# A change to a kernel

A Trainium2 kernel in raw Bass. Each change is traced through the code before it is run; then its result is given, and at the end why.

## The inputs

From the reference program:

~~~python
kernel_name = 'mk_metaformer_d1_conv_nhwc1024_r4_0f139f'
~~~

The reference program's inputs, by name, type and shape:

~~~text
x: float32 [8, 16, 16, 256]
L0_conv_Wq: float32 [256, 256]
L0_conv_bq: float32 [256]
L0_conv_Wk: float32 [256, 256]
L0_conv_bk: float32 [256]
L0_conv_Wv: float32 [256, 256]
L0_conv_bv: float32 [256]
L0_conv_Wo: float32 [256, 256]
L0_conv_bo: float32 [256]
L0_conv_sigma: float32 [1]
L0_ffn_wg: float32 [256, 8]
L0_ffn_w1: float32 [8, 256, 1024]
L0_ffn_w2: float32 [8, 1024, 256]
~~~

## The kernel

This version passes the check below. Parts that the changes do not touch are left out, as marked.

~~~python
import numpy as np
from contextlib import ExitStack
import concourse.bass as bass
from concourse import mybir
B, HH, WW, D = 8, 16, 16, 256
TB = HH * WW
N = B * TB
P = 128
DC = D // P
NT = N // P
E, F = 8, 1024
CAP = N // E
FC = F // P
EPS_C, EPS_T = 1e-6, 1e-5
COL_TOK, COL_GATE, COL_NMR, COL_RSTD = D, D + 1, D + 2, D + 3
RW = D + 4
NOWHERE = 2 * N
OFF = -1e30
# ... lines 19 to 43 stand in the diff
def wait(eng, sem, value):
    if isinstance(value, int) and value <= 0:
        return
    eng.wait_ge(sem, value)
class Chain:
    def __init__(self, eng, sem, start, steps):
        self.eng, self.sem, self.start, self.steps, self.n = eng, sem, start, steps, 0
    def mark(self, instruction):
        instruction.then_inc(self.sem, 1)
        self.n += 1
    def done(self, instruction=None):
        if instruction is not None:
            self.mark(instruction)
# ... lines 57 to 64 stand in the diff
        def sb(name, shape, dt=f32):
            return ctx.enter_context(nc.sbuf_tensor(name, shape, dt))
        def bank(name):
# ... lines 68 to 84 stand in the diff
        wg_sb = sb("wg_sb", [P, DC, E])
        sigma_sb = sb("sigma_sb", [P, 1])
        decay = sb("decay", [P, 2])
        mask_row, mask_col = sb("mask_row", [P, P]), sb("mask_col", [P, 2 * TB])
        a_sb = sb("a_sb", [P, DC, D])
        woT = sb("woT", [P, DC, D])
        mT = sb("mT", [P, DC, D])
# ... lines 92 to 98 stand in the diff
        xn = sb("xn", [P, 2, D])
        xb = [sb(f"xb{j}", [P, 2, D]) for j in range(2)]
        xT = [sb(f"xT{j}", [P, DC, TB]) for j in range(2)]
        qT = [sb(f"qT{j}", [P, DC, TB]) for j in range(2)]
        v_sb = sb("v_sb", [P, 2, D])
# ... lines 104 to 109 left out
        row = [sb(f"row{j}", [P, 2, RW]) for j in range(2)]
# ... lines 111 to 114 left out
        lmax, shifted, lexp = sb("lmax", [P, 2]), sb("shifted", [P, 2, E]), sb("lexp", [P, 2, E])
        ranked, rmax = sb("ranked", [P, 2, E]), sb("rmax", [P, 2])
        chosen = sb("chosen", [P, 2, E], bf16)
        both = sb("both", [P, E], bf16)
        before = [sb(f"before{j}", [P, E], bf16) for j in range(2)]
        gsum = sb("gsum", [P, 2])
# ... lines 121 to 132 stand in the diff
        def halves(j):
            return banks[j][:, :].rearrange("p (a b) -> p a b", a=2)
# ... lines 135 to 147 stand in the diff
        y_sent = [sem(f"y_sent{j}") for j in range(2)]
        slots_empty, empty_ready = sem("slots_empty"), sem("empty_ready")
        tables = sem("tables")
        setup_step = sem("setup_step")
        fold_a, fold_wo, fold_m, fold_b = sem("fold_a"), sem("fold_wo"), sem("fold_m"), sem("fold_b")
        a_ready, wo_ready, m_ready, b_ready = sem("a_ready"), sem("wo_ready"), sem("m_ready"), sem("b_ready")
        var_ready, rstd_ready, nmr_ready = sem("var_ready"), sem("rstd_ready"), sem("nmr_ready")
        xn_ready, xb_ready = sem("xn_ready"), sem("xb_ready")
        xT_made, xT_ready = sem("xT_made"), sem("xT_ready")
# ... lines 157 to 161 left out
        o_made, x2_ready = sem("o_made"), sem("x2_ready")
        var2_ready, rstd2_ready, xn2_ready = sem("var2_ready"), sem("rstd2_ready"), sem("xn2_ready")
        x2T_made, x2T_ready = sem("x2T_made"), sem("x2T_ready")
        logit_made, shifted_ready, lexp_ready = sem("logit_made"), sem("shifted_ready"), sem("lexp_ready")
# ... lines 166 to 174 stand in the diff
        block = ctx.enter_context(nc.Block())
        x_view = x.rearrange("b h w d -> (b h w) d").rearrange("(t p) d -> p t d", p=P)
        out_rows = out.rearrange("b h w d -> (b h w) d")
        out_view = out_rows.rearrange("(t p) d -> p t d", p=P)
        slots_view = slots.rearrange("(t p) r -> p t r", p=P)
        w1_view = w1.rearrange("e (c p) f -> e p c f", p=P)
        w2_view = w2.rearrange("e (c p) d -> e p c d", p=P)
        def matrix(w):
            return w.rearrange("(c p) d -> p c d", p=P)
        def pairs(eng, first, last, body):
            assert (last - first) % 2 == 1
            with eng.Fori(0, (last - first + 1) // 2) as turn:
                for step in range(2):
                    n = first + step
                    body(turn + n // 2, n % 2)
        def peeled(n, body, **how):
# ... lines 191 to 224 stand in the diff
            pool.wait_ge(token_ready, 1)
            nc.gpsimd.memset(empty[:, COL_TOK:COL_TOK + 1].bitcast(i32), NOWHERE).then_inc(empty_ready, 1)
            for g, (a, b) in enumerate(((0, 4), (4, NT))):
# ... lines 228 to 234 stand in the diff
                    nc.gpsimd.indirect_dma_start(
                        slots, bass.IndirectOffsetOnAxis(ap=slot[j][:, t:t + 1].bitcast(u32), axis=0),
# ... lines 237 to 253 stand in the diff
            for j in range(2):
                pool.wait_ge(x2_stored[j], 16 * (B // 2))
            def scatter_y(k, j):
                wait_apart(pool, y_ready[j], k + 1, pool_passed)
                for c in range(2):
# ... lines 259 to 265 stand in the diff
            for d in range(DC):
# ... lines 267 to 279 stand in the diff
            step.then_inc(fold_b, 1)
            def transpose_x(k, j):
                i = 2 * k + j
                pe.wait_ge(xn_ready, i + 1)
                wait(pe, xT_ready, i)
# ... lines 285 to 287 left out
                step.then_inc(xT_made, 1)
            def query(k, j):
                i = 2 * k + j
                pe.wait_ge(xT_ready, i + 1)
                wait(pe, q_ready, 2 * i)
# ... lines 293 to 296 left out
            def batch(k, j, before_it=True, next_one=True):
# ... lines 298 to 300 left out
                wait(pe, top_ready, i)
# ... lines 302 to 305 left out
                wait(pe, v_ready, i)
# ... lines 307 to 317 left out
                wait(pe, pT_ready, i)
# ... lines 319 to 322 left out
                if before_it:
                    logits(i - 1)
                pe.wait_ge(pT_ready, i + 1)
                pe.wait_ge(v_ready, i + 1)
                wait(pe, x2_ready, i)
# ... lines 328 to 346 stand in the diff
                step.then_inc(logit_made, 1)
            def counts(i, j):
                pe.wait_ge(chosen_ready, i + 1)
                nc.tensor.matmul(ps_count[:, 0, :], upper[:, :], chosen[:, 0, :], start=True, stop=False)
                nc.tensor.matmul(ps_count[:, 0, :], ones[:, :], before[j][:, :], start=False, stop=True)
                nc.tensor.matmul(ps_count[:, 1, :], upper[:, :], chosen[:, 1, :], start=True, stop=False)
                nc.tensor.matmul(ps_count[:, 1, :], ones[:, :], chosen[:, 0, :], start=False, stop=False)
                nc.tensor.matmul(ps_count[:, 1, :], ones[:, :], before[j][:, :], start=False, stop=True).then_inc(count_made, 1)
            peeled(0, transpose_x)
            pe.wait_ge(wo_ready, 1)
            for d in range(DC):
                for m in range(DC):
                    step = nc.tensor.matmul(ps_v[:, d, :], wv_sb[:, m, d * P:(d + 1) * P], woT[:, m, :], start=m == 0, stop=m == DC - 1)
            step.then_inc(fold_m, 1)
            for m in range(DC):
                step = nc.tensor.matmul(banks[5][:, 0:D], bv_wide[:, m, :], woT[:, m, :], start=m == 0, stop=m == DC - 1)
            step.then_inc(fold_b, 1)
            pe.wait_ge(a_ready, 1)
            peeled(0, query)
            pe.wait_ge(m_ready, 1)
            pe.wait_ge(b_ready, 1)
            peeled(0, batch, before_it=False)
            pairs(pe, 1, B - 2, batch)
            peeled(B - 1, batch, next_one=False)
            transpose_x2(B - 1)
            logits(B - 1)
            counts(B - 1, (B - 1) % 2)
# ... lines 374 to 403 stand in the diff
                if two_on:
                    gather_T(k + 1, j)
                expert_out(k, j)
            peeled(0, gather_T)
            peeled(1, gather_T)
# ... lines 409 to 427 stand in the diff
            nc.scalar.activation(woT[:, :, :], ps_s, ACT.Copy).then_inc(wo_ready, 1)
# ... lines 429 to 434 stand in the diff
                for d in range(DC):
# ... lines 436 to 441 stand in the diff
                    nc.scalar.activation(e_row[:, t, :], s_row[:, t, :], ACT.Exp, bias=ntop[:, 2 + t:3 + t], accum_out=esum[:, 2 + t:3 + t]).then_inc(e_ready, 1)
                if before_it:
                    transposed_x2(i - 1)
                act.wait_ge(v_made, i + 1)
                wait(act, o_made, i)
                nc.scalar.activation(v_sb[:, :, :], ps_v, ACT.Copy).then_inc(v_ready, 1)
# ... lines 448 to 450 left out
                nc.scalar.activation(pT[:, :, :], ps_pT, ACT.Copy).then_inc(pT_ready, 1)
                if before_it:
# ... lines 453 to 483 stand in the diff
            pairs(act, 0, E - 3, expert)
            peeled(E - 2, expert, two_on=False)
        @block.vector
        def _(dve):
            setup = Chain(dve, setup_step, 0, None)
# ... lines 489 to 492 left out
            def first_norm(a, b):
                for i in range(a, b):
                    if i % 4 == 0:
                        dve.wait_ge(x_in[i // 4], 16)
                    setup.mark(nc.vector.bn_stats(stats[:, i, :], x_sb[:, i, :]))
                setup.done()
                for i in range(a, b):
                    setup.mark(nc.vector.bn_aggr(mean_var[:, i, :], stats[:, i, :]))
                setup.done()
                nc.vector.tensor_scalar(var_eps[:, a:b], mean_var[:, a:b, 1], EPS_C, None, ALU.add).then_inc(var_ready, 1)
            def first_norm_offsets(g, a, b):
# ... lines 504 to 538 stand in the diff
            first_norm(4, NT)
            first_norm_offsets(1, 4, NT)
            dve.wait_ge(nmr_ready, 2)
            def maxima(k, j):
                i = 2 * k + j
                chain = Chain(dve, attn_step, 8 * i, 5)
# ... lines 545 to 553 left out
                nc.vector.tensor_scalar(ntop[:, :], top[:, :], -1.0, None, ALU.mult).then_inc(top_ready, 1)
            def probabilities(k, j):
                i = 2 * k + j
                chain = Chain(dve, attn_step, 8 * i + 4, 3)
                dve.wait_ge(e_ready, 4 * i + 4)
                chain.done(nc.vector.reciprocal(einv[:, :], esum[:, :]))
                wait(dve, pT_made, i)
# ... lines 561 to 563 left out
                own = [prob[:, t, t * P:(t + 1) * P] for t in range(2)]
                nc.vector.scalar_tensor_tensor(own[0], e_row[:, 0, :], einv[:, 2:3], own[0], ALU.mult, ALU.add).then_inc(attn_step, 1)
                nc.vector.scalar_tensor_tensor(own[1], e_row[:, 1, :], einv[:, 3:4], own[1], ALU.mult, ALU.add).then_inc(prob_ready, 1)
            def residual(k, j):
                i = 2 * k + j
# ... lines 569 to 576 stand in the diff
                    chain.mark(nc.vector.bn_stats(stats2[:, t, :], row[j][:, t, 0:D]))
                chain.done()
                dve.sem_inc(dve_passed, 1)
                for t in range(2):
                    chain.mark(nc.vector.bn_aggr(mean_var2[:, t, :], stats2[:, t, :]))
                chain.done()
                nc.vector.tensor_scalar(var_eps2[:, :], mean_var2[:, :, 1], EPS_T, None, ALU.add).then_inc(var2_ready, 1)
            def normalised(k, j):
                i = 2 * k + j
# ... lines 586 to 592 stand in the diff
                step.then_inc(xn2_ready, 1)
            def wide(a):
# ... lines 595 to 613 stand in the diff
                chain = Chain(dve, place_step, 6 * i, 6)
                dve.wait_ge(lexp_ready, i + 1)
                chain.mark(nc.vector.tensor_reduce(gsum[:, :], lexp[:, :, :], axis=AX.X, op=ALU.add))
                dve.wait_ge(count_made, i + 1)
# ... lines 618 to 621 left out
                chain.done(nc.vector.scalar_tensor_tensor(place[:, :], rmax[:, :], -float(CAP), loc[:, :], ALU.mult, ALU.add))
                nc.vector.scalar_tensor_tensor(slot[j][:, :], place[:, :], float(CAP * E - 1), over[:, :], ALU.add, ALU.add).then_inc(slot_ready, 1)
                chain.close()
            def batch(k, j, before_it=True, next_one=True):
# ... lines 626 to 633 stand in the diff
                if next_one:
                    transposed_x(*((k, 1) if j == 0 else (k + 1, 0)))
                probabilities(k, j)
# ... lines 637 to 651 stand in the diff
                                                   sl[:, bass.ds(r, 1), COL_NMR:COL_NMR + 1], ALU.mult, ALU.add)
# ... lines 653 to 659 stand in the diff
                    r = 4 * k + 2 * j + t
# ... lines 661 to 675 stand in the diff
    import concourse.bacc as bacc
# ... lines 677 to 684 stand in the diff
    slots = nc.dram_tensor("slots", [N, RW], mybir.dt.float32, kind="Internal").ap()
    out = nc.dram_tensor("out_0", [B, HH, WW, D], mybir.dt.float32, kind="ExternalOutput").ap()
    build(nc, *args, slots, out)
    r = run_bass_kernel_spmd(nc, [arrays], core_ids=[0])
    return r.results[0]["out_0"]
~~~

## The check

Each version is built for the chip and then run in the instruction-level simulator with its race detector on. The run must end, and the outputs must be finite and agree with the reference within bounds. A version can fail by a data race, a semaphore race, a deadlock, NaN or inf, wrong values, a read of memory that it has not written, or a refusal by the build. The simulator fills memory that was never written with NaN and refuses most reads of bytes that still belong to an earlier tile.

## Change 1, to the kernel above

~~~diff
--- before.py
+++ after.py
@@ -19,25 +19,18 @@
 def shape_constants():
     p = np.arange(P)
     k = np.arange(P)
+    kk = np.arange(TB)
     same_row = (p[:, None] // WW) == (k[None, :] // WW)
-    dist_row = np.where(same_row, (p[:, None] % WW - k[None, :] % WW) ** 2, 0).astype(np.float32)
-    off_row = np.where(same_row, 0.0, OFF).astype(np.float32)
-    kk = np.arange(TB)
-    dist_col, off_col = [], []
-    for t in range(TB // P):
-        q = t * P + p
-        same_col = (q[:, None] % WW) == (kk[None, :] % WW)
-        dist_col.append(np.where(same_col, (q[:, None] // WW - kk[None, :] // WW) ** 2, 0))
-        off_col.append(np.where(same_col, 0.0, OFF))
-    dist_col = np.concatenate(dist_col, 1).astype(np.float32)
-    off_col = np.concatenate(off_col, 1).astype(np.float32)
+    dist_row = np.where(same_row, (p[:, None] % WW - k[None, :] % WW) ** 2, 0)
+    same_col = (p[:, None] % WW) == (kk[None, :] % WW)
+    dist_col = [np.where(same_col, ((t * P + p[:, None]) // WW - kk[None, :] // WW) ** 2, 0) for t in range(TB // P)]
+    upper = k[:, None] <= k[None, :]
+    rank = np.tile(E - np.arange(E), (P, 2))
+    table = np.concatenate([upper, dist_row, ~same_row, *dist_col, ~same_col, rank], 1).astype(np.float16)
     ident = np.eye(P, dtype=np.float32)
-    upper = (k[:, None] <= k[None, :]).astype(np.float32)
-    rank = np.tile(E - np.arange(E), (P, 2)).astype(np.float32)
-    f = np.concatenate([ident, upper, dist_row, off_row, dist_col, off_col, rank], 1)
     token = (np.arange(NT)[None, :] * P + p[:, None]).astype(np.int32)
-    return np.ascontiguousarray(f), np.ascontiguousarray(token)
-CONST_W = 4 * P + 4 * TB + 2 * E
+    return np.ascontiguousarray(table), ident, np.ascontiguousarray(token)
+TABLE_W = 3 * P + 3 * TB + 2 * E
 def wait_apart(eng, sem, value, passed):
     wait(eng, sem, value)
     eng.sem_inc(passed, 1)
@@ -57,8 +50,8 @@
         self.eng.wait_ge(self.sem, self.start + self.n)
     def close(self):
         assert self.n == self.steps, (self.n, self.steps)
-def build(nc, x, Wq, bq, Wk, bk, Wv, bv, Wo, bo, sigma, wg, w1, w2, consts, tokens, slots, out):
-    f32, bf16, i32, u32 = mybir.dt.float32, mybir.dt.bfloat16, mybir.dt.int32, mybir.dt.uint32
+def build(nc, x, Wq, bq, Wk, bk, Wv, bv, Wo, bo, sigma, wg, w1, w2, tables_in, eye, tokens, slots, out):
+    f32, f32r, f16, bf16, i32, u32 = mybir.dt.float32, mybir.dt.float32r, mybir.dt.float16, mybir.dt.bfloat16, mybir.dt.int32, mybir.dt.uint32
     ALU, ACT, AX = mybir.AluOpType, mybir.ActivationFunctionType, mybir.AxisListType
     ctx = ExitStack()
     with ctx:
@@ -68,17 +61,17 @@
             return ctx.enter_context(nc.psum_tensor(name, [P, 512], f32))
         def sem(name):
             return ctx.enter_context(nc.semaphore(name))
-        const = sb("const", [P, CONST_W])
-        ident = const[:, 0:P]
-        upper_f = const[:, P:2 * P]
-        dist_row, off_row = const[:, 2 * P:3 * P], const[:, 3 * P:4 * P]
-        c0 = 4 * P
-        dist_col, off_col = const[:, c0:c0 + 2 * TB], const[:, c0 + 2 * TB:c0 + 4 * TB]
-        rank = const[:, c0 + 4 * TB:c0 + 4 * TB + 2 * E]
+        table = sb("table", [P, TABLE_W], f16)
+        upper_in, dist_row, far_row = (table[:, n * P:(n + 1) * P] for n in range(3))
+        dist_col, far_col = table[:, 3 * P:3 * P + 2 * TB], table[:, 3 * P + 2 * TB:3 * P + 3 * TB]
+        rank = table[:, 3 * P + 3 * TB:TABLE_W].rearrange("p (a b) -> p a b", a=2)
+        ident_sb = sb("ident", [P, P])
+        ident = ident_sb[:, :]
         token = sb("token", [P, NT], i32)
         upper = sb("upper", [P, P], bf16)
         ones = sb("ones", [P, P], bf16)
-        wq_sb, wk_sb, wv_sb, wo_sb = (sb(n, [P, DC, D]) for n in ("wq_sb", "wk_sb", "wv_sb", "wo_sb"))
+        w1_in_sb, w2_in_sb = sb("w1_in_sb", [P, DC, F]), sb("w2_in_sb", [P, FC, D])
+        wq_sb, wk_sb, wv_sb, wo_sb = (w2_in_sb[:, DC * n:DC * (n + 1), :] for n in range(4))
         bq_sb, bv_sb = sb("bq_sb", [P, DC]), sb("bv_sb", [P, DC])
         bv_wide = sb("bv_wide", [P, DC, P])
         bo_sb = sb("bo_sb", [P, D])
@@ -92,7 +85,9 @@
         qbias = sb("qbias", [P, DC])
         obias = sb("obias", [P, D])
         minus_half = sb("minus_half", [P, NT])
-        x_sb = sb("x_sb", [P, NT, D])
+        sl_sb = sb("sl", [P, NT * RW])
+        sl = sl_sb[:, :].rearrange("p (t r) -> p t r", t=NT)
+        x_sb = sl_sb[:, 0:NT * D].rearrange("p (t d) -> p t d", t=NT)
         stats = sb("stats", [P, NT, 6])
         mean_var = sb("mean_var", [P, NT, 2])
         var_eps, rstd, nmr = sb("var_eps", [P, NT]), sb("rstd", [P, NT]), sb("nmr", [P, NT])
@@ -121,12 +116,11 @@
         counted, loc, over, place = sb("counted", [P, 2, E]), sb("loc", [P, 2]), sb("over", [P, 2]), sb("place", [P, 2])
         slot = [sb(f"slot{j}", [P, 2], i32) for j in range(2)]
         empty = sb("empty", [P, RW])
-        sl = sb("sl", [P, NT, RW])
         xs = [sb(f"xs{j}", [P, 2, D]) for j in range(2)]
-        xgT = [sb(f"xgT{j}", [P, DC, CAP]) for j in range(2)]
-        w1_sb = [sb(f"w1_sb{j}", [P, DC, F]) for j in range(2)]
-        w2_sb = [sb(f"w2_sb{j}", [P, FC, D]) for j in range(2)]
-        hT = [sb(f"hT{j}", [P, FC, CAP]) for j in range(2)]
+        xg_high, xg_low = ([sb(f"xg_{n}{j}", [P, DC, CAP], f32r) for j in range(2)] for n in ("high", "low"))
+        w1_high, w1_low = ([sb(f"w1_{n}{j}", [P, DC, F], f32r) for j in range(2)] for n in ("high", "low"))
+        w2_high, w2_low = ([sb(f"w2_{n}{j}", [P, FC, D], f32r) for j in range(2)] for n in ("high", "low"))
+        h_high, h_low = ([sb(f"h_{n}{j}", [P, FC, CAP], f32r) for j in range(2)] for n in ("high", "low"))
         y = [sb(f"y{j}", [P, 2, D]) for j in range(2)]
         goal = [sb(f"goal{j}", [P, 2], i32) for j in range(2)]
         banks = [bank(f"bank{j}") for j in range(8)]
@@ -135,13 +129,14 @@
         ps_xT, ps_q, ps_s, ps_v, ps_pT, ps_o, ps_x2T = (halves(j) for j in range(7))
         ps_logit = banks[7][:, 0:2 * E].rearrange("p (a b) -> p a b", a=2)
         ps_count = banks[7][:, 2 * E:4 * E].rearrange("p (a b) -> p a b", a=2)
-        ps_h = [halves(0), halves(1)]
+        ps_h = [halves(n) for n in range(FC // 2)]
         ps_gT = halves(6)
         ps_y = [halves(4), halves(5)]
-        const_in, weights_in, small_in = sem("const_in"), sem("weights_in"), sem("small_in")
+        const_in, eye_in, weights_in, small_in = sem("const_in"), sem("eye_in"), sem("weights_in"), sem("small_in")
         x_in = [sem(f"x_in{j}") for j in range(4)]
-        w1_in = [sem(f"w1_in{j}") for j in range(2)]
-        w2_in = [sem(f"w2_in{j}") for j in range(2)]
+        w1_in, w2_in = sem("w1_in"), sem("w2_in")
+        w1_high_ready, w1_split, w2_high_ready, w2_split = (sem(n) for n in ("w1_high_ready", "w1_split", "w2_high_ready", "w2_split"))
+        row_free, y_free = sem("row_free"), sem("y_free")
         slots_in = [sem(f"slots_in{j}") for j in range(2)]
         x2_stored = [sem(f"x2_stored{j}") for j in range(2)]
         row_sent = [sem(f"row_sent{j}") for j in range(2)]
@@ -166,9 +161,9 @@
         chosen_ready, count_made, slot_ready = sem("chosen_ready"), sem("count_made"), sem("slot_ready")
         token_ready = sem("token_ready")
         attn_step, norm_step = sem("attn_step"), sem("norm_step")
-        choose_step, place_step = sem("choose_step"), sem("place_step")
+        choose_step, place_step, total_step = sem("choose_step"), sem("place_step"), sem("total_step")
         xs_ready, gT_made, gT_ready = sem("xs_ready"), sem("gT_made"), sem("gT_ready")
-        h_made, h_ready = sem("h_made"), sem("h_ready")
+        xg_split, h_made, h_high_ready, h_split = sem("xg_split"), sem("h_made"), sem("h_high_ready"), sem("h_split")
         y_made, y_ready = sem("y_made"), [sem(f"y_ready{j}") for j in range(2)]
         goal_ready = sem("goal_ready")
         pool_passed, dve_passed = sem("pool_passed"), sem("dve_passed")
@@ -191,34 +186,54 @@
             body(n // 2, n % 2, **how)
         @block.sync
         def _(sp):
-            for g in range(4):
+            sp.dma_start(x_sb[:, 0:4, :], x_view[:, 0:4, :]).then_inc(x_in[0], 16)
+            sp.dma_start(wk_sb, matrix(Wk)).then_inc(weights_in, 16)
+            sp.dma_start(wv_sb, matrix(Wv)).then_inc(weights_in, 16)
+            for g in range(1, 4):
                 sp.dma_start(x_sb[:, 4 * g:4 * g + 4, :], x_view[:, 4 * g:4 * g + 4, :]).then_inc(x_in[g], 16)
+            sp.sem_inc(row_free, 2)
+            sp.wait_ge(xT_made, 1)
             sp.wait_ge(empty_ready, 1)
             sp.dma_start(slots_view, empty[:, None, :].to_broadcast([P, NT, RW])).then_inc(slots_empty, 16)
-            for e in range(2):
-                sp.dma_start(w1_sb[e][:, :, :], w1_view[e]).then_inc(w1_in[e], 16)
-                sp.dma_start(w2_sb[e][:, :, :], w2_view[e]).then_inc(w2_in[e], 16)
+            sp.dma_start(w1_in_sb[:, :, :], w1_view[0]).then_inc(w1_in, 16)
+            sp.wait_ge(fold_m, 1)
+            sp.dma_start(w2_in_sb[:, :, :], w2_view[0]).then_inc(w2_in, 16)
             def store_x2(k, j):
                 sp.wait_ge(x2_ready, 2 * k + j + 1)
                 sp.dma_start(out_view[:, bass.ds(4 * k + 2 * j, 2), :], row[j][:, :, 0:D]).then_inc(x2_stored[j], 16)
-            pairs(sp, 0, B - 1, store_x2)
-            for j in range(2):
-                sp.wait_ge(row_sent[j], 32 * (B // 2))
+                sp.wait_ge(x2_stored[j], 16 * (k + 1))
+                sp.wait_ge(row_sent[j], 32 * (k + 1))
+                sp.sem_inc(row_free, 1)
+            peeled(0, store_x2)
+            sp.wait_ge(w1_split, 1)
+            sp.dma_start(w1_in_sb[:, :, :], w1_view[1]).then_inc(w1_in, 16)
+            sp.wait_ge(w2_split, 1)
+            sp.dma_start(w2_in_sb[:, :, :], w2_view[1]).then_inc(w2_in, 16)
+            pairs(sp, 1, B - 2, store_x2)
+            peeled(B - 1, store_x2)
             def load_slots(k, j):
                 wait(sp, slots_in[j], 16 * k)
                 sp.dma_start(sl[:, bass.ds(4 * k + 2 * j, 2), :], slots_view[:, bass.ds(4 * k + 2 * j, 2), :]).then_inc(slots_in[j], 16)
             peeled(0, load_slots)
             peeled(1, load_slots)
+            sp.wait_ge(w1_split, 2)
+            sp.dma_start(w1_in_sb[:, :, :], w1_view[2]).then_inc(w1_in, 16)
             pairs(sp, 2, E - 1, load_slots)
-            def load_weights(k, j):
-                sp.wait_ge(h_made, (FC // 2) * (2 * k + j - 1))
-                sp.dma_start(w1_sb[j][:, :, :], w1_view[2 * k + j]).then_inc(w1_in[j], 16)
-                sp.wait_ge(y_made, 2 * k + j - 1)
-                sp.dma_start(w2_sb[j][:, :, :], w2_view[2 * k + j]).then_inc(w2_in[j], 16)
-            pairs(sp, 2, E - 1, load_weights)
+            sp.sem_inc(y_free, 2)
+            def load_weights(k, j, w1_too=True):
+                e = 2 * k + j
+                sp.wait_ge(w2_split, e)
+                sp.dma_start(w2_in_sb[:, :, :], w2_view[e]).then_inc(w2_in, 16)
+                if w1_too:
+                    sp.wait_ge(w1_split, e + 1)
+                    sp.dma_start(w1_in_sb[:, :, :], w1_view[e + 1]).then_inc(w1_in, 16)
+                sp.wait_ge(y_sent[j], 32 * k)
+                sp.sem_inc(y_free, 1)
+            pairs(sp, 2, E - 3, load_weights)
+            peeled(E - 2, load_weights)
+            peeled(E - 1, load_weights, w1_too=False)
             for j in range(2):
                 sp.wait_ge(y_sent[j], 32 * (E // 2))
-                sp.wait_ge(x2_stored[j], 16 * (B // 2))
         @block.gpsimd
         def _(pool):
             nc.gpsimd.memset(empty[:, :], 0.0).then_inc(token_ready, 1)
@@ -228,7 +243,6 @@
                 pool.wait_ge(var_ready, g + 1)
                 nc.gpsimd.tensor_tensor(rstd[:, a:b], var_eps[:, a:b], minus_half[:, a:b], ALU.pow).then_inc(rstd_ready, 1)
             pool.wait_ge(b_ready, 1)
-            pool.wait_ge(slots_empty, 16)
             def scatter_rows(k, j):
                 wait_apart(pool, slot_ready, 2 * k + j + 1, pool_passed)
                 for t in range(2):
@@ -237,17 +251,21 @@
                         row[j][:, t, :], None, bounds_check=N - 1, oob_is_err=False).then_inc(row_sent[j], 16)
             def batch(k, j, before_it=True):
                 i = 2 * k + j
-                wait(pool, x2_ready, i - 1)
                 nc.gpsimd.tensor_tensor(xb[j][:, :, :], x_sb[:, bass.ds(4 * k + 2 * j, 2), :],
                                         obias[:, None, :].to_broadcast([P, 2, D]), ALU.add).then_inc(xb_ready, 1)
-                if before_it:
-                    if j == 1:
-                        scatter_rows(k, 0)
-                    else:
-                        scatter_rows(k - 1, 1)
                 pool.wait_ge(var2_ready, i + 1)
                 nc.gpsimd.tensor_tensor(row[j][:, :, COL_RSTD], var_eps2[:, :], minus_half[:, 0:2], ALU.pow).then_inc(rstd2_ready, 1)
+                if before_it:
+                    scatter_rows(*((k, 0) if j == 1 else (k - 1, 1)))
+            def split_w2(n, j):
+                pool.wait_ge(w2_high_ready, n + 1)
+                for part in range(2):
+                    half = slice(part * FC // 2, (part + 1) * FC // 2)
+                    step = nc.gpsimd.tensor_tensor(w2_low[j][:, half, :], w2_in_sb[:, half, :], w2_high[j][:, half, :].bitcast(f32), ALU.subtract)
+                step.then_inc(w2_split, 1)
             peeled(0, batch, before_it=False)
+            split_w2(0, 0)
+            pool.wait_ge(slots_empty, 16)
             pairs(pool, 1, B - 2, batch)
             peeled(B - 1, batch)
             scatter_rows(B // 2 - 1, 1)
@@ -259,7 +277,12 @@
                     nc.gpsimd.indirect_dma_start(
                         out_rows, bass.IndirectOffsetOnAxis(ap=goal[j][:, c:c + 1].bitcast(u32), axis=0),
                         y[j][:, c, :], None, bounds_check=N - 1, oob_is_err=False).then_inc(y_sent[j], 16)
-            pairs(pool, 0, E - 1, scatter_y)
+            def expert(k, j):
+                split_w2(2 * k + j + 1, 1 - j)
+                scatter_y(k, j)
+            pairs(pool, 0, E - 3, expert)
+            peeled(E - 2, expert)
+            peeled(E - 1, scatter_y)
         @block.tensor
         def _(pe):
             pe.wait_ge(weights_in, 64)
@@ -267,13 +290,12 @@
                 for c in range(DC):
                     step = nc.tensor.matmul(ps_q[:, d, :], wq_sb[:, c, d * P:(d + 1) * P], wk_sb[:, c, :], start=c == 0, stop=c == DC - 1)
             step.then_inc(fold_a, 1)
-            pe.wait_ge(const_in, 32)
+            pe.wait_ge(eye_in, 16)
             for c in range(DC):
                 for m in range(DC):
                     step = nc.tensor.transpose(ps_s[:, m, c * P:(c + 1) * P], wo_sb[:, c, m * P:(m + 1) * P], ident)
             step.then_inc(fold_wo, 1)
             pe.wait_ge(small_in, 80)
-            pe.wait_ge(tables, 1)
             for d in range(DC):
                 for c in range(DC):
                     step = nc.tensor.matmul(banks[7][:, 4 * E + d:4 * E + d + 1], wk_sb[:, c, d * P:(d + 1) * P], bq_sb[:, c:c + 1], start=c == 0, stop=c == DC - 1)
@@ -328,19 +350,17 @@
                 for t in range(2):
                     for c in range(2):
                         step = nc.tensor.matmul(ps_o[:, t, :], pT[:, c, t * P:(t + 1) * P], v_sb[:, c, :], start=c == 0, stop=c == 1)
+                    if t == 0 and before_it:
+                        counts(i - 1, 1 - j)
                 step.then_inc(o_made, 1)
-                if before_it:
-                    counts(i - 1, 1 - j)
             def transpose_x2(i):
                 pe.wait_ge(xn2_ready, i + 1)
-                wait(pe, x2T_ready, i)
                 for t in range(2):
                     for c in range(DC):
                         step = nc.tensor.transpose(ps_x2T[:, c, t * P:(t + 1) * P], xn2[:, t, c * P:(c + 1) * P], ident)
                 step.then_inc(x2T_made, 1)
             def logits(i):
                 pe.wait_ge(x2T_ready, i + 1)
-                wait(pe, slot_ready, i)
                 for t in range(2):
                     for c in range(DC):
                         step = nc.tensor.matmul(ps_logit[:, t, :], x2T[:, c, t * P:(t + 1) * P], wg_sb[:, c, :], start=c == 0, stop=c == DC - 1)
@@ -374,30 +394,37 @@
             def gather_T(k, j):
                 e = 2 * k + j
                 pe.wait_ge(xs_ready, e + 1)
-                wait(pe, gT_ready, e)
+                wait(pe, xg_split, e)
                 for t in range(2):
                     for c in range(DC):
                         step = nc.tensor.transpose(ps_gT[:, c, t * P:(t + 1) * P], xs[j][:, t, c * P:(c + 1) * P], ident)
                 step.then_inc(gT_made, 1)
+            def three_passes(out_ap, stationary, moving, start, stop):
+                (a_high, a_low), (b_high, b_low) = stationary, moving
+                nc.tensor.matmul(out_ap, a_high, b_high, start=start, stop=False)
+                nc.tensor.matmul(out_ap, a_high, b_low, start=False, stop=False)
+                return nc.tensor.matmul(out_ap, a_low, b_high, start=False, stop=stop)
             def hidden(k, j):
                 e = 2 * k + j
-                pe.wait_ge(w1_in[j], 16 * (k + 1))
-                pe.wait_ge(gT_ready, e + 1)
+                pe.wait_ge(w1_split, e + 1)
+                pe.wait_ge(xg_split, e + 1)
                 for q in range(FC // 2):
-                    wait(pe, h_ready, (FC // 2) * e + q - 1)
+                    wait(pe, h_split, (FC // 2) * (e - 1) + q + 1)
                     for u in range(2):
-                        f = 2 * q + u
+                        f = slice((2 * q + u) * P, (2 * q + u + 1) * P)
                         for c in range(DC):
-                            step = nc.tensor.matmul(ps_h[q % 2][:, u, :], w1_sb[j][:, c, f * P:(f + 1) * P], xgT[j][:, c, :], start=c == 0, stop=c == DC - 1)
+                            step = three_passes(ps_h[q][:, u, :], (w1_high[j][:, c, f], w1_low[j][:, c, f]),
+                                                (xg_high[j][:, c, :], xg_low[j][:, c, :]), c == 0, c == DC - 1)
                     step.then_inc(h_made, 1)
             def expert_out(k, j):
                 e = 2 * k + j
-                pe.wait_ge(w2_in[j], 16 * (k + 1))
-                pe.wait_ge(h_ready, (FC // 2) * (e + 1))
-                wait(pe, y_ready[j], k)
-                for t in range(2):
+                pe.wait_ge(w2_split, e + 1)
+                pe.wait_ge(h_split, (FC // 2) * (e + 1))
+                for t in range(2):
+                    own = slice(t * P, (t + 1) * P)
                     for f in range(FC):
-                        step = nc.tensor.matmul(ps_y[j][:, t, :], hT[j][:, f, t * P:(t + 1) * P], w2_sb[j][:, f, :], start=f == 0, stop=f == FC - 1)
+                        step = three_passes(ps_y[j][:, t, :], (h_high[j][:, f, own], h_low[j][:, f, own]),
+                                            (w2_high[j][:, f, :], w2_low[j][:, f, :]), f == 0, f == FC - 1)
                 step.then_inc(y_made, 1)
             def expert(k, j, two_on=True):
                 hidden(*((k, 1) if j == 0 else (k + 1, 0)))
@@ -409,19 +436,31 @@
             peeled(0, hidden)
             pairs(pe, 0, E - 3, expert)
             peeled(E - 2, expert, two_on=False)
+            pe.wait_ge(y_ready[1], E // 2 - 1)
             peeled(E - 1, expert_out)
         @block.scalar
         def _(act):
-            for dst, src in ((wq_sb, Wq), (wk_sb, Wk), (wo_sb, Wo), (wv_sb, Wv)):
-                act.dma_start(dst[:, :, :], matrix(src)).then_inc(weights_in, 16)
-            act.dma_start(const[:, :], consts).then_inc(const_in, 16)
-            act.dma_start(token[:, :], tokens).then_inc(const_in, 16)
+            act.dma_start(wq_sb, matrix(Wq)).then_inc(weights_in, 16)
+            act.dma_start(ident_sb[:, :], eye).then_inc(eye_in, 16)
+            act.dma_start(wo_sb, matrix(Wo)).then_inc(weights_in, 16)
             with nc.allow_non_contiguous_dma(reason="bias columns of 128"):
                 act.dma_start(bq_sb[:, :], bq.rearrange("(c p) -> p c", p=P)).then_inc(small_in, 16)
                 act.dma_start(bv_sb[:, :], bv.rearrange("(c p) -> p c", p=P)).then_inc(small_in, 16)
             act.dma_start(sigma_sb[:, :], sigma[None, :].to_broadcast([P, 1])).then_inc(small_in, 16)
             act.dma_start(bo_sb[:, :], bo[None, :].to_broadcast([P, D])).then_inc(small_in, 16)
             act.dma_start(wg_sb[:, :, :], wg.rearrange("(c p) e -> p c e", p=P)).then_inc(small_in, 16)
+            act.dma_start(table[:, :], tables_in).then_inc(const_in, 16)
+            act.dma_start(token[:, :], tokens).then_inc(const_in, 16)
+            def normalised_x(k, j):
+                i = 2 * k + j
+                wait(act, xT_made, i)
+                for t in range(2):
+                    r = 4 * k + 2 * j + t
+                    step = nc.scalar.activation(xn[:, t, :], x_sb[:, bass.ds(r, 1), :], ACT.Identity,
+                                                scale=rstd[:, bass.ds(r, 1)], bias=nmr[:, bass.ds(r, 1)])
+                step.then_inc(xn_ready, 1)
+            act.wait_ge(nmr_ready, 1)
+            peeled(0, normalised_x)
             act.wait_ge(fold_a, 1)
             nc.scalar.activation(a_sb[:, :, :], ps_q, ACT.Copy).then_inc(a_ready, 1)
             act.wait_ge(fold_wo, 1)
@@ -429,6 +468,7 @@
             act.wait_ge(fold_m, 1)
             nc.scalar.activation(mT[:, :, :], ps_v, ACT.Copy).then_inc(m_ready, 1)
             act.wait_ge(b_ready, 1)
+            act.wait_ge(nmr_ready, 2)
             def query(k, j):
                 i = 2 * k + j
                 act.wait_ge(q_made, i + 1)
@@ -436,6 +476,8 @@
                     nc.scalar.activation(qT[j][:, d, :], ps_q[:, d, :], ACT.Identity, bias=qbias[:, d:d + 1]).then_inc(q_ready, 1)
             def batch(k, j, before_it=True, next_one=True):
                 i = 2 * k + j
+                if next_one:
+                    normalised_x(*((k, 1) if j == 0 else (k + 1, 0)))
                 act.wait_ge(top_ready, i + 1)
                 for t in range(2):
                     nc.scalar.activation(e_col[:, t, :], s_col[:, t, :], ACT.Exp, bias=ntop[:, t:t + 1], accum_out=esum[:, t:t + 1]).then_inc(e_ready, 1)
@@ -453,31 +495,46 @@
                     gate_exp(i - 1)
             def transposed_x2(i):
                 act.wait_ge(x2T_made, i + 1)
-                wait(act, logit_made, i)
                 nc.scalar.activation(x2T[:, :, :], ps_x2T, ACT.Copy).then_inc(x2T_ready, 1)
             def gate_exp(i):
                 act.wait_ge(shifted_ready, i + 1)
                 nc.scalar.activation(lexp[:, :, :], shifted[:, :, :], ACT.Exp).then_inc(lexp_ready, 1)
+            def split_w(high, loaded, raw, ready, n, j):
+                act.wait_ge(loaded, 16 * (n + 1))
+                parts = raw.shape[1] // 2
+                for part in range(2):
+                    half = slice(part * parts, (part + 1) * parts)
+                    step = nc.scalar.activation(high[j][:, half, :], raw[:, half, :], ACT.Copy)
+                step.then_inc(ready, 1)
+            def split_w1(n, j):
+                split_w(w1_high, w1_in, w1_in_sb, w1_high_ready, n, j)
+            def split_w2(n, j):
+                split_w(w2_high, w2_in, w2_in_sb, w2_high_ready, n, j)
             peeled(0, query)
             peeled(0, batch, before_it=False)
+            split_w1(0, 0)
+            split_w2(0, 0)
             pairs(act, 1, B - 2, batch)
             peeled(B - 1, batch, next_one=False)
             transposed_x2(B - 1)
             gate_exp(B - 1)
             def gathered_T(k, j):
                 act.wait_ge(gT_made, 2 * k + j + 1)
-                wait(act, h_made, (FC // 2) * (2 * k + j - 1))
-                nc.scalar.activation(xgT[j][:, :, :], ps_gT, ACT.Copy).then_inc(gT_ready, 1)
-            def hidden(k, j):
-                e = 2 * k + j
-                wait(act, y_made, e - 1)
+                nc.scalar.activation(xg_high[j][:, :, :], ps_gT, ACT.Copy).then_inc(gT_ready, 1)
+            def hidden(k, j, w2_next=None):
+                e = 2 * k + j
                 for q in range(FC // 2):
                     act.wait_ge(h_made, (FC // 2) * e + q + 1)
-                    nc.scalar.activation(hT[j][:, 2 * q:2 * q + 2, :], ps_h[q % 2], ACT.Relu).then_inc(h_ready, 1)
+                    nc.scalar.activation(h_high[j][:, 2 * q:2 * q + 2, :], ps_h[q], ACT.Relu).then_inc(h_high_ready, 1)
+                    if q == 1 and w2_next:
+                        split_w2(*w2_next)
             def expert(k, j, two_on=True):
-                hidden(*((k, 1) if j == 0 else (k + 1, 0)))
+                e = 2 * k + j
+                hidden(*((k, 1) if j == 0 else (k + 1, 0)), w2_next=(e + 1, 1 - j))
                 if two_on:
                     gathered_T(k + 1, j)
+                    split_w1(e + 2, j)
+            split_w1(1, 1)
             peeled(0, gathered_T)
             peeled(1, gathered_T)
             peeled(0, hidden)
@@ -504,35 +561,28 @@
                 dve.wait_ge(rstd_ready, g + 1)
                 nc.vector.scalar_tensor_tensor(nmr[:, a:b], mean_var[:, a:b, 0], -1.0, rstd[:, a:b], ALU.mult, ALU.mult).then_inc(nmr_ready, 1)
             first_norm(0, 4)
+            first_norm_offsets(0, 0, 4)
             dve.wait_ge(small_in, 80)
             for c in range(DC):
                 setup.mark(nc.vector.tensor_scalar(bv_wide[:, c, :], bv_wide[:, c, :], bv_sb[:, c:c + 1], None, ALU.mult))
             dve.wait_ge(const_in, 32)
-            nc.vector.tensor_copy(upper[:, :], upper_f).then_inc(tables, 1)
+            setup.mark(nc.vector.tensor_scalar(mask_row[:, :], far_row, OFF, None, ALU.mult))
+            for t in range(2):
+                setup.mark(nc.vector.tensor_scalar(mask_col[:, t * TB:(t + 1) * TB], far_col, OFF, None, ALU.mult))
+            setup.mark(nc.vector.tensor_copy(upper[:, :], upper_in))
             setup.done(nc.vector.tensor_tensor(decay[:, 0:1], sigma_sb[:, :], sigma_sb[:, :], ALU.mult))
             setup.done(nc.vector.reciprocal(decay[:, 1:2], decay[:, 0:1]))
             setup.done(nc.vector.tensor_scalar(decay[:, 0:1], decay[:, 1:2], -0.5, None, ALU.mult))
-            setup.mark(nc.vector.scalar_tensor_tensor(mask_row[:, :], dist_row, decay[:, 0:1], off_row, ALU.mult, ALU.add))
-            setup.mark(nc.vector.scalar_tensor_tensor(mask_col[:, :], dist_col, decay[:, 0:1], off_col, ALU.mult, ALU.add))
-            first_norm_offsets(0, 0, 4)
+            setup.mark(nc.vector.scalar_tensor_tensor(mask_row[:, :], dist_row, decay[:, 0:1], mask_row[:, :], ALU.mult, ALU.add))
+            setup.mark(nc.vector.scalar_tensor_tensor(mask_col[:, :], dist_col, decay[:, 0:1], mask_col[:, :], ALU.mult, ALU.add))
             dve.wait_ge(fold_b, 1)
-            setup.mark(nc.vector.tensor_copy(qbias[:, :], banks[7][:, 4 * E:4 * E + DC]))
-            def normalised_x(k, j):
-                i = 2 * k + j
-                wait(dve, xT_made, i)
-                for t in range(2):
-                    r = 4 * k + 2 * j + t
-                    step = nc.vector.tensor_scalar(xn[:, t, :], x_sb[:, bass.ds(r, 1), :], rstd[:, bass.ds(r, 1)],
-                                                   nmr[:, bass.ds(r, 1)], ALU.mult, ALU.add)
-                step.then_inc(xn_ready, 1)
+            nc.vector.tensor_copy(qbias[:, :], banks[7][:, 4 * E:4 * E + DC]).then_inc(tables, 1)
             def transposed_x(k, j):
                 i = 2 * k + j
                 dve.wait_ge(xT_made, i + 1)
                 wait(dve, v_made, i - 1)
                 wait(dve, s_made, i - 1)
                 nc.vector.tensor_copy(xT[j][:, :, :], ps_xT).then_inc(xT_ready, 1)
-            dve.wait_ge(nmr_ready, 1)
-            peeled(0, normalised_x)
             peeled(0, transposed_x)
             dve.wait_ge(fold_b, 2)
             nc.vector.scalar_tensor_tensor(obias[:, :], banks[5][:, 0:D], 2.0, bo_sb[:, :], ALU.mult, ALU.add).then_inc(b_ready, 1)
@@ -569,8 +619,7 @@
                 chain = Chain(dve, norm_step, 5 * i, 4)
                 dve.wait_ge(o_made, i + 1)
                 dve.wait_ge(xb_ready, i + 1)
-                wait(dve, x2_stored[j], 16 * k)
-                wait(dve, row_sent[j], 32 * k)
+                dve.wait_ge(row_free, i + 1)
                 nc.vector.tensor_tensor(row[j][:, :, 0:D], ps_o, xb[j][:, :, :], ALU.add).then_inc(x2_ready, 1)
                 dve.wait_ge(x2_ready, i + 1)
                 for t in range(2):
@@ -586,7 +635,6 @@
                 chain = Chain(dve, norm_step, 5 * i + 4, 1)
                 dve.wait_ge(rstd2_ready, i + 1)
                 chain.done(nc.vector.scalar_tensor_tensor(row[j][:, :, COL_NMR], mean_var2[:, :, 0], -1.0, row[j][:, :, COL_RSTD], ALU.mult, ALU.mult))
-                wait(dve, x2T_made, i)
                 for t in range(2):
                     step = nc.vector.tensor_scalar(xn2[:, t, :], row[j][:, t, 0:D], row[j][:, t, COL_RSTD:COL_RSTD + 1],
                                                    row[j][:, t, COL_NMR:COL_NMR + 1], ALU.mult, ALU.add)
@@ -595,19 +643,21 @@
                 return a.unsqueeze(2).to_broadcast([P, 2, E])
             def choose(k, j):
                 i = 2 * k + j
-                chain = Chain(dve, choose_step, 6 * i, 6)
+                chain = Chain(dve, choose_step, 4 * i, 4)
                 dve.wait_ge(logit_made, i + 1)
                 chain.done(nc.vector.tensor_reduce(lmax[:, :], ps_logit, axis=AX.X, op=ALU.max))
                 nc.vector.tensor_tensor(shifted[:, :, :], ps_logit, wide(lmax[:, :]), ALU.subtract).then_inc(shifted_ready, 1)
                 dve.wait_ge(shifted_ready, i + 1)
-                chain.done(nc.vector.scalar_tensor_tensor(ranked[:, :, :], shifted[:, :, :], 0.0, rank.rearrange("p (a b) -> p a b", a=2), ALU.is_equal, ALU.mult))
+                chain.done(nc.vector.scalar_tensor_tensor(ranked[:, :, :], shifted[:, :, :], 0.0, rank, ALU.is_equal, ALU.mult))
                 chain.done(nc.vector.tensor_reduce(rmax[:, :], ranked[:, :, :], axis=AX.X, op=ALU.max))
-                nc.vector.tensor_tensor(chosen[:, :, :], rank.rearrange("p (a b) -> p a b", a=2), wide(rmax[:, :]), ALU.is_equal).then_inc(chosen_ready, 1)
-                wait(dve, count_made, i)
-                dve.wait_ge(chosen_ready, i + 1)
+                nc.vector.tensor_tensor(chosen[:, :, :], rank, wide(rmax[:, :]), ALU.is_equal).then_inc(chosen_ready, 1)
+                chain.mark(nc.vector.tensor_copy(row[j][:, :, COL_TOK].bitcast(i32), token[:, bass.ds(4 * k + 2 * j, 2)]))
+                chain.close()
+            def running_totals(k, j):
+                i = 2 * k + j
+                chain = Chain(dve, total_step, 2 * i, 2)
                 chain.done(nc.vector.tensor_tensor(both[:, :], chosen[:, 0, :], chosen[:, 1, :], ALU.add))
-                chain.done(nc.vector.tensor_tensor(before[1 - j][:, :], before[j][:, :], both[:, :], ALU.add))
-                chain.mark(nc.vector.tensor_copy(row[j][:, :, COL_TOK].bitcast(i32), token[:, bass.ds(4 * k + 2 * j, 2)]))
+                chain.mark(nc.vector.tensor_tensor(before[1 - j][:, :], before[j][:, :], both[:, :], ALU.add))
                 chain.close()
             def place_rows(k, j):
                 i = 2 * k + j
@@ -626,8 +676,6 @@
                 kb, jb = (k, 0) if j == 1 else (k - 1, 1)
                 if before_it:
                     residual(kb, jb)
-                if next_one:
-                    normalised_x(*((k, 1) if j == 0 else (k + 1, 0)))
                 maxima(k, j)
                 if before_it:
                     normalised(kb, jb)
@@ -637,15 +685,10 @@
                 if before_it:
                     choose(kb, jb)
                     place_rows(kb, jb)
-            peeled(0, batch, before_it=False)
-            pairs(dve, 1, B - 2, batch)
-            peeled(B - 1, batch, next_one=False)
-            for part in (residual, normalised, choose, place_rows):
-                peeled(B - 1, part)
+                    running_totals(kb, jb)
             def gathered(k, j):
                 e = 2 * k + j
                 dve.wait_ge(slots_in[j], 16 * (k + 1))
-                wait(dve, gT_made, e - 1)
                 for t in range(2):
                     r = 4 * k + 2 * j + t
                     step = nc.vector.tensor_scalar(xs[j][:, t, :], sl[:, bass.ds(r, 1), 0:D], sl[:, bass.ds(r, 1), COL_RSTD:COL_RSTD + 1],
@@ -653,7 +696,7 @@
                 step.then_inc(xs_ready, 1)
             def output_rows(k, j):
                 e = 2 * k + j
-                wait(dve, y_sent[j], 32 * k)
+                dve.wait_ge(y_free, e + 1)
                 nc.vector.tensor_copy(goal[j][:, :], sl[:, bass.ds(4 * k + 2 * j, 2), COL_TOK].bitcast(i32)).then_inc(goal_ready, 1)
                 dve.wait_ge(y_made, e + 1)
                 for t in range(2):
@@ -661,15 +704,43 @@
                     step = nc.vector.scalar_tensor_tensor(y[j][:, t, :], ps_y[j][:, t, :], sl[:, bass.ds(r, 1), COL_GATE:COL_GATE + 1],
                                                           sl[:, bass.ds(r, 1), 0:D], ALU.mult, ALU.add)
                 step.then_inc(y_ready[j], 1)
+            def split_w1(n, j):
+                dve.wait_ge(w1_high_ready, n + 1)
+                for c in range(DC):
+                    step = nc.vector.tensor_tensor(w1_low[j][:, c, :], w1_in_sb[:, c, :], w1_high[j][:, c, :].bitcast(f32), ALU.subtract)
+                step.then_inc(w1_split, 1)
+            def gathered_low(k, j):
+                dve.wait_ge(gT_ready, 2 * k + j + 1)
+                nc.vector.tensor_tensor(xg_low[j][:, :, :], ps_gT, xg_high[j][:, :, :].bitcast(f32), ALU.subtract).then_inc(xg_split, 1)
+            def hidden_low(k, j):
+                e = 2 * k + j
+                for q in range(FC // 2):
+                    dve.wait_ge(h_high_ready, (FC // 2) * e + q + 1)
+                    nc.vector.scalar_tensor_tensor(h_low[j][:, 2 * q:2 * q + 2, :], ps_h[q], 0.0,
+                                                   h_high[j][:, 2 * q:2 * q + 2, :].bitcast(f32), ALU.max, ALU.subtract).then_inc(h_split, 1)
             def expert(k, j, two_on=True):
                 if two_on:
                     gathered(k + 1, j)
+                hidden_low(*((k, 1) if j == 0 else (k + 1, 0)))
+                if two_on:
+                    gathered_low(k + 1, j)
+                    split_w1(2 * k + j + 2, j)
                 output_rows(k, j)
-            peeled(0, gathered)
-            peeled(1, gathered)
+            peeled(0, batch, before_it=False)
+            split_w1(0, 0)
+            pairs(dve, 1, B - 2, batch)
+            peeled(B - 1, batch, next_one=False)
+            for part in (residual, normalised, choose, place_rows):
+                peeled(B - 1, part)
+            split_w1(1, 1)
+            for n in range(2):
+                peeled(n, gathered)
+            for n in range(2):
+                peeled(n, gathered_low)
+            peeled(0, hidden_low)
             pairs(dve, 0, E - 3, expert)
             peeled(E - 2, expert, two_on=False)
-            peeled(E - 1, expert, two_on=False)
+            peeled(E - 1, output_rows)
 _INS = ["x", "L0_conv_Wq", "L0_conv_bq", "L0_conv_Wk", "L0_conv_bk", "L0_conv_Wv", "L0_conv_bv", "L0_conv_Wo",
         "L0_conv_bo", "L0_conv_sigma", "L0_ffn_wg", "L0_ffn_w1", "L0_ffn_w2"]
 def kernel(**inputs):
@@ -677,8 +748,8 @@
     from concourse.bass_utils import run_bass_kernel_spmd
     nc = bacc.Bacc("TRN2", target_bir_lowering=False, num_devices=1)
     arrays, args = {}, []
-    table, token = shape_constants()
-    for name, a in [(n, inputs[n]) for n in _INS] + [("consts", table), ("tokens", token)]:
+    table, ident, token = shape_constants()
+    for name, a in [(n, inputs[n]) for n in _INS] + [("tables", table), ("eye", ident), ("tokens", token)]:
         a = np.ascontiguousarray(a)
         arrays[f"in_{name}"] = a
         args.append(nc.dram_tensor(f"in_{name}", a.shape, mybir.dt.from_np(a.dtype), kind="ExternalInput").ap())
~~~

### Trace

**1. The hunks, in order.**
- Constants: one fp16 `table` (W = 384+768+16 = 1168), a separate `ident`, and `far_*` flags.
- `build`: `wq_sb`..`wv_sb` become quarters of `w2_in_sb`; `x_sb` becomes part of `sl_sb`; f32r high/low pairs for xg, w1, w2, h.
- PSUM: `ps_h` covers banks 0-3; `ps_gT` stays on 6, `ps_y` on 4 and 5.
- Semaphores: new `eye_in`, `w1_in`, `w2_in`, split semaphores, `row_free`, `y_free`, `total_step`.
- SP: new load order, and storing now raises `row_free`.
- Pool: `scatter_rows` comes later, `split_w2` is new.
- PE: `const_in` becomes `eye_in`, `pe.wait_ge(tables, 1)` goes, `counts` moves between the two `ps_o` halves, three passes per product.
- ACT: takes over `normalised_x`, makes the high parts.
- DVE: `first_norm_offsets(0, 0, 4)` moves ahead of `bv_wide`; the `tables` increment moves from the `upper` copy to the `qbias` copy; `running_totals` split out; low parts added.
- Host: three constant arrays.

**2. Space.** Printed buffers per partition: constants, staging, masks and folds up to `minus_half` 31748; `sl` 16640; statistics 704; `xn`, `xb`, `xT`, `qT`, `v_sb` 16384. That is 65476. `row`, `empty`, `xs`, `y` add 13392; xg 8192; w1, w2, h 98304. This gives about 185 KB, with `sl` counted once. The omitted attention buffers are a few tiles of 1 to 2 KiB. The Trainium skill's SBUF page gives about 208 KiB usable, so there is room of more than 5 KiB by the shapes that the uses imply.

**3. Staging aliases.** Does the first `w2_in_sb` load overwrite a weight still being read? SP has `sp.wait_ge(fold_m, 1)`. PE issues reads of `wq_sb`, `wk_sb`, `wo_sb`, then the `bq` product on `wk_sb`, then `wv_sb` with `fold_m`. The TensorE page states that matmuls complete in program order, so the count covers all four quarters. `weights_in` reaches 64 through two loads on SP and two on ACT. Closed.

**4. `x_sb` inside `sl_sb`.** `load_slots` first writes after `peeled(B - 1, store_x2)`, which waits `x2_ready` 8. That increment follows `xb_ready` 8 and `o_made` 8, hence the last Pool read and, through `xn_ready`, the last ACT read. Each store also waits `row_sent[j]` 32*(k+1), so the slots are filled. Closed.

**5. The removed wait on `tables`.** What did it protect? Before, DVE wrote `bv_wide` with `nc.vector.tensor_scalar(bv_wide[:, c, :], bv_wide[:, c, :], bv_sb[:, c:c + 1], None, ALU.mult)`, then copied `upper` with an increment of `tables`; PE waited for it. It covered `upper` and `bv_wide`. For `upper`, `counts` still has `pe.wait_ge(chosen_ready, i + 1)`, raised by DVE far later. For `bv_wide`, the reader is `nc.tensor.matmul(banks[5][:, 0:D], bv_wide[:, m, :], woT[:, m, :], ...)`, the second `fold_b` product.

PE's waits up to that product are now:
- `weights_in` 64, `eye_in` 16, `small_in` 80: DMA counts. `small_in` says that `bv_sb` landed, not that DVE has used it.
- `xn_ready` 1 in `transpose_x(0)`: raised by ACT after `act.wait_ge(nmr_ready, 1)`; `xT_ready` is 0 there and skipped.
- `wo_ready` 1: raised by ACT after `fold_wo`, a PE count.

Does `nmr_ready` 1 carry it? In the new DVE order `first_norm_offsets(0, 0, 4)` raises it, and only afterwards come `dve.wait_ge(small_in, 80)` and the `bv_wide` products. So it precedes the writes. Before the change, that call stood after them.

Does any other DVE count reach PE earlier? `a_ready`, `query` with `xT_ready`, `m_ready` and `b_ready` all come after the `bv_wide` matmul in PE's order. `tables` is now raised by `nc.vector.tensor_copy(qbias[:, :], banks[7][:, 4 * E:4 * E + DC])`, and no printed line waits for it. The three omitted lines of `transpose_x` fit its two loops and transpose, but are not seen. So on the printed lines nothing orders DVE's writes of `bv_wide` before PE's read. The architecture page says engines synchronise only through semaphores. This is a data race.

**6. How real is it?** DVE usually gets through `bv_wide` soon after `nmr`, while PE must still wait for two ACT activations, two ACT copies and four products. So values would probably be right, but a slow `small_in` load blocks both engines and leaves no order between them. A race detector that follows semaphores reports it.

**7. `qbias`.** ACT reads it in `query` after `b_ready` 1, raised by a later DVE instruction; the Vector queue is strict FIFO. In this respect nothing changed for ACT.

**8. `row_free`.** Starts at 2. `residual(0)` needs 1, `residual(1)` 2, `residual(2)` 3. The third comes from `store_x2(0)`, after `row_sent[0]` 32, issued in Pool batch 1 after `var2_ready` 2, which `residual(1)` raises. No cycle. The Pool's `slots_empty` needs `xT_made` 1 and `empty_ready`, both early.

**9. Moved counts.** `counts(i-1)` sits before the second `ps_o` half; it waits `chosen_ready` i from `choose(i-1)`, which DVE reaches after `probabilities(i)` and needs no `o_made(i)`. `running_totals` writes `before[1 - j]` after `place_rows` waited `count_made`. The choose chain has 4 steps and the totals chain 2, as declared.

**10. Expert phase.** `w1_high[0]` for expert 2 is written by ACT after `hidden(1)`, whose `h_made` 5..8 implies that `hidden(0)` ended. `w2_high[0]` for expert 2 follows `h_made` of expert 2, after `expert_out(0)` in PE order. `ps_y[0]` for expert 2 is rewritten after `h_split` 12, raised in DVE's expert 1, after `output_rows(0)`. `gather_T(1)` waits `xg_split` 1, for which DVE has `gathered` twice before. `load_weights(2)` waits `w2_split` 2 and `w1_split` 3, both made in turn 0; `y_free` 3 follows `y_sent[0]` 32. The last trip has `w1_too=False` and `y_ready[1]` 3. These close.

**11. Masks.** For t = 1 the column class is (128+p) % 16 = p % 16, so one `far_col` serves both halves. Flags times `OFF` in fp32 give the former masks; squares up to 225 are exact in fp16.

**12. Weighing.** One fault was found: `bv_wide`, written by DVE and read by PE in the setup, lost its only ordering when the wait went and `nmr` was hoisted. It lies at the start of the run, before any expert work, and is unordered on every schedule. The forecast is a data race report; a pass would need an order that no printed line gives.

Verdict before the run: it fails with a data race (chance of passing: 13 in 100).

### Result

The version failed with a data race.

~~~text
RaceCondition: Single-core race (core 0)
READ(bv_wide) without proper synchronization with prior op WRITE(bv_wide) which is DVE instruction #15, but this READ is only synchronized with DVE instructions through #14.
Prior Instruction I-1436 : DVE TensorScalarPtr wait:S[small_in]>=80 out=[dt.float32@bv_wide_set:[[256, 128], [1, 128]]] in=[dt.float32@bv_wide_set:[[256, 128], [1, 128]], dt.float32@bv_sb_set:[[2, 128], [1, 1]]] op0=AluOpType.mult reverse0=False op1=AluOpType.bypass reverse1=False apply_transpose=False is_tensor_scalar_addr=False is_scalar_tensor_tensor=False is_tensor_tensor_scan=False negate_second_output=False  update:S[setup_step]++1
Current Instruction I-407 :  PE Matmult out=[dt.float32@bank5_set:[[512, 128], [1, 256]]] in=[dt.float32@woT_set:[[512, 128], [1, 256]], dt.float32@bv_wide_set:[[256, 128], [1, 128]]] start_tensor_calc=True stop_tensor_calc=False tile_size=(128, 128) tile_position=(0, 0) 
~~~

## Trying a fix

Step 5 found it. I-1436, DVE #15 with `small_in`>=80, is the first `bv_wide` product; PE's I-407 is the `banks[5]` matmul. Cover through #14 fits `nmr_ready` 1. PE needs a count raised after both products; `tables`, already raised by the `qbias` copy, supplies it.

~~~diff
--- before.py
+++ after.py
@@ -379,4 +379,5 @@
                     step = nc.tensor.matmul(ps_v[:, d, :], wv_sb[:, m, d * P:(d + 1) * P], woT[:, m, :], start=m == 0, stop=m == DC - 1)
             step.then_inc(fold_m, 1)
+            pe.wait_ge(tables, 1)
             for m in range(DC):
                 step = nc.tensor.matmul(banks[5][:, 0:D], bv_wide[:, m, :], woT[:, m, :], start=m == 0, stop=m == DC - 1)
~~~

The `qbias` copy follows both `bv_wide` products in DVE's queue, and DVE has already waited on their `setup_step` marks, so `tables` 1 covers them. The copy needs `fold_b` 1, which PE raises before this wait, so no cycle arises. No space or count changes. The remaining risk is a later race in the attention or expert phases that this early report hid. Chance of passing: 86 in 100.

The patched version passed the check.

The pass confirms the ordering that the patch adds and shows no second fault; the patched version was not run on a chip. The patch cures the race but adds more order than `bv_wide` needs: PE now also waits for `const_in` 32, the masks, `decay` and the `qbias` copy. An increment of `tables` on the last `bv_wide` product would be narrower.

## Why change 1 failed

The rule is the architecture page's: engines synchronise only through semaphores, and unsynced access to the same memory is a real hazard. Before the change, `pe.wait_ge(tables, 1)` stood before the `bv_wide` matmul, and DVE raised `tables` only after both `bv_wide` products. `xn_ready` 1, then raised by DVE after the same products, gave the same order a second time. Change 1 deletes the wait, and `xn_ready` 1 now comes from ACT after `nmr_ready` 1, which DVE raises before the products. On silicon PE could therefore read `bv_wide` too early if the products came late; no run here shows wrong values.

The trace in hindsight. The forecast of a data race was right, and step 5 decided it: it listed PE's remaining waits and saw that `nmr_ready` 1 "precedes the writes". The byte counts of step 2, the `row_free` trips of step 8 and the expert counts of step 10 hold when recounted. Step 2 guessed at the left-out attention buffers, and step 5 noted three unseen lines of `transpose_x`; the message settles the latter, since no order beyond #14 reached PE. Step 6's view that values would probably be right was not put to a run. Step 12's "its only ordering" is false: before the change `xn_ready` 1 from DVE's `normalised_x` ordered `bv_wide` as well, so deleting the wait alone would not have opened the race. Most of what steps 8 to 11 trace lies past the first stop; the patched version ran through them and showed no fault there.

To carry over. When a wait is deleted, or an increment is moved or handed to another engine, list every pair of accesses that it ordered, and check for each that a remaining semaphore chain is raised after the earlier access and waited for before the later one.
